# A change to a kernel

A Trainium2 kernel in Tile for eight cores. Each change is traced through the code before it is run; then its result is given, and at the end why.

## The inputs

From the reference program:

~~~python
kernel_name = 'mk_sandwich_d1_jaxref_r8_b0f2b5'
~~~

The reference program's inputs, by name, type and shape, before any split over the cores:

~~~text
L0_attn_x: bfloat16 [8, 256, 256]
L0_attn_Wq: bfloat16 [256, 256]
L0_attn_Wk: bfloat16 [256, 64]
L0_attn_Wv: bfloat16 [256, 64]
L0_attn_Wo: bfloat16 [256, 256]
L0_attn_b_out: bfloat16 [256]
L0_ffn_w_router: bfloat16 [8, 256]
L0_ffn_wg: bfloat16 [8, 640, 256]
L0_ffn_wu: bfloat16 [8, 640, 256]
L0_ffn_wd: bfloat16 [8, 256, 640]
L0_ffn_sg: bfloat16 [2, 640, 256]
L0_ffn_su: bfloat16 [2, 640, 256]
L0_ffn_sd: bfloat16 [2, 256, 640]
~~~

## The kernel

This version passes the check below.

~~~python
import numpy as np
import concourse.bass as bass
from concourse import mybir
F32 = mybir.dt.float32
BF = mybir.dt.bfloat16
H16 = mybir.dt.float16
ACT = mybir.ActivationFunctionType
ALU = mybir.AluOpType
AX = mybir.AxisListType
T, D, NH, NG, HD = 256, 256, 32, 8, 8
E, I = 8, 640
PMAX = 60000.0
HOLD = 16
FALLBACK = True
SCALE = 1.0 / np.sqrt(8.0)
NEG = -1.0e30
def input_shard_spec():
    return {"L0_attn_x": (("core_a", "core_b", "hbm"), None, None)}
def _consts():
    h = np.zeros((128, 1664), np.float32)
    h[:, 0:128] = np.eye(128)
    inv = 1.0 / 10000.0 ** (np.arange(0, HD, 2, dtype=np.float32) / HD)
    fr = np.outer(np.arange(T, dtype=np.float32), inv)
    p = np.arange(128)
    h[:, 128:128 + T] = np.cos(fr).T[p % 4]
    h[:, 128 + T:128 + 2 * T] = np.sin(fr).T[p % 4] * np.where(p % 8 < 4, -1.0, 1.0)[:, None]
    for k in range(4):
        h[:, 640 + 128 * k:768 + 128 * k] = ((p % 32) // 8 == k)[:, None]
        h[:, 1152 + 128 * k:1280 + 128 * k] = (p // 32 == k)[:, None]
    sel = np.zeros((128, 4, 128), np.float32)
    for j in range(4):
        for g in range(4):
            for d in range(8):
                sel[32 * g + 8 * j + d, j, 32 * g + d] = 1.0
    f = np.zeros((128, 142), np.float32)
    f[:, 0:128] = np.eye(128)
    for k in range(4):
        f[:, 128 + k] = (p % 32) // 8 == k
    f[:, 132] = p % 32 != 8
    f[:, 133] = -1.0 * (p % 32 == 8)
    for k in range(4):
        f[:, 134 + k] = p // 32 == k
    for tb in range(2):
        f[:, 138 + tb] = 1.0 / ((p + 128 * tb) * 2.0 ** -7 + 2.0 ** -14)
    b = np.zeros((128, 256), np.float32)
    b[:, 0:128] = np.where(p[None, :] > p[:, None], NEG, 0.0)
    b[:, 128:] = np.eye(128)
    return h, sel.reshape(128, 512), f, b
def kernel(tc, ins, outs):
    nc = tc.nc
    x_d = ins["L0_attn_x"]
    h_np, sel_np, f_np, b_np = _consts()
    import ml_dtypes
    ch_d = nc.inline_tensor(h_np.astype(np.float16), name="ch16")
    cs_d = nc.inline_tensor(sel_np.astype(np.float16), name="csel")
    cf_d = nc.inline_tensor(f_np, name="cf32")
    cb_d = nc.inline_tensor(b_np.astype(ml_dtypes.bfloat16), name="cbf")
    SYNC = mybir.DependencyInfo(mybir.DependencyClass.Sync, mybir.DependencyReason.DATA)
    with tc.sbuf_pool(name="w", bufs=1) as wp, tc.sbuf_pool(name="wk", bufs=3) as wk, \
            tc.psum_pool(name="ps", bufs=3) as ps:
        BUFS = {"s2": 3, "ms": 1, "pv": 1}
        def P(shape, dt, tag):
            return ps.tile(shape, dt, tag=tag, name=tag, bufs=BUFS[tag])
        def S2():
            return P([128, 2, 512], F32, "s2")
        MANUAL = {mybir.EngineType.PE, mybir.EngineType.Activation, mybir.EngineType.DVE, mybir.EngineType.Pool}
        msched = tc.manual_schedule(engines=MANUAL)
        msched.__enter__()
        res = wp.tile([128, 2, D + 2], BF, name="res")
        wz = wp.tile([128, 512], H16, name="wz")
        nc.vector.memset(wz[:], 0.0)
        wbank = P([128, 512], F32, "pv")
        def warm(n, bank=wbank[:]):
            for _ in range(n):
                nc.tensor.matmul(bank, lhsT=wz[:, 0:128], rhs=wz[:, 0:bank.shape[1]], start=True, stop=True, skip_group_check=True)
        x_sb = wp.tile([128, 2, D], BF, name="x_sb")
        wq = wp.tile([128, 2, 256], BF, name="wq")
        wkk = wp.tile([128, 2, 64], BF, name="wkk")
        wv = wp.tile([128, 2, 64], BF, name="wv")
        ch = wp.tile([128, 640], H16, name="ch")
        cm = wp.tile([128, 2, 4, 128], H16, name="cm")
        cf = wp.tile([128, f_np.shape[1]], F32, name="cf")
        cb = wp.tile([128, 256], BF, name="cb")
        cs = wp.tile([128, 4, 128], H16, name="cs")
        wo = wp.tile([128, 2, 256], BF, name="wo")
        bo = wp.tile([128, 256], BF, name="bo")
        wr = wp.tile([8, 256], BF, name="wr")
        nc.sync.dma_start(out=x_sb[:, 0, :], in_=x_d[0, 0:128])
        nc.scalar.dma_start(out=wkk[:], in_=ins["L0_attn_Wk"].rearrange("(k p) c -> p k c", p=128))
        nc.sync.dma_start(out=wq[:], in_=ins["L0_attn_Wq"].rearrange("(k p) c -> p k c", p=128))
        nc.scalar.dma_start(out=ch[:], in_=ch_d[:, 0:640])
        nc.sync.dma_start(out=x_sb[:, 1, :], in_=x_d[0, 128:256])
        nc.scalar.dma_start(out=cm[:].rearrange("p a j t -> p (a j t)"), in_=ch_d[:, 640:1664])
        nc.sync.dma_start(out=wv[:], in_=ins["L0_attn_Wv"].rearrange("(k p) c -> p k c", p=128))
        def late_loads():
            nc.gpsimd.dma_start(out=wo[:], in_=ins["L0_attn_Wo"].rearrange("(k p) c -> p k c", p=128))
            nc.gpsimd.dma_start(out=bo[:], in_=ins["L0_attn_b_out"].rearrange("(o c) -> o c", o=1).broadcast_to([128, 256]))
            nc.gpsimd.dma_start(out=cf[:], in_=cf_d[:, :])
            nc.gpsimd.dma_start(out=cb[:], in_=cb_d[:, :])
            nc.gpsimd.dma_start(out=wr[:], in_=ins["L0_ffn_w_router"][:, :])
            nc.gpsimd.dma_start(out=cs[:].rearrange("p j m -> p (j m)"), in_=cs_d[:, :])
        identh = ch[:, 0:128]
        cosT = ch[:, 128:128 + T]
        sinT = ch[:, 128 + T:128 + 2 * T]
        ident32 = cf[:, 0:128]
        lo = cf[:, 138:140]
        maskb = cb[:, 0:128]
        identb = cb[:, 128:256]
        nc.scalar.preload_act_table(ACT.Exp)
        nhalf = wp.tile([128, 2], F32, name="nhalf")
        nc.gpsimd.memset(nhalf[:], -0.5)
        eps = wp.tile([128, 1], F32, name="eps")
        nc.gpsimd.memset(eps[:], 1e-5)
        econ = wp.tile([128, 8], F32, name="econ")
        nc.gpsimd.memset(econ[:], float(np.exp(1.0)))
        va = wp.tile([128, 2, NG, 9], H16, name="va")
        nc.gpsimd.memset(va[:, :, :, 8:9], 1.0)
        onec = wp.tile([128, 1], BF, name="onec")
        nc.gpsimd.memset(res[:, 1, D:D + 2], 0.0)
        nc.gpsimd.memset(onec[:], 1.0)
        rank = wp.tile([128, 8], F32, name="rank")
        for e in range(8):
            nc.gpsimd.memset(rank[:, e:e + 1], float(8 - e))
        warm(8)
        tri = wp.tile([128, 512], H16, name="tri")
        nc.gpsimd.memset(tri[:], 1.0)
        nc.gpsimd.affine_select(out=tri[:], in_=tri[:], pattern=[[0, 4], [1, 128]], compare_op=ALU.is_ge,
                                fill=0.0, base=0, channel_multiplier=-1)
        neg = wp.tile([128, 128], H16, name="neg")
        nc.gpsimd.memset(neg[:], 0.0)
        nc.gpsimd.affine_select(out=neg[:], in_=neg[:], pattern=[[1, 128]], compare_op=ALU.is_ge,
                                fill=-60000.0, base=0, channel_multiplier=-1)
        def ln_stats(src, name, keep=None):
            pool = wk if keep is None else wp
            mv = pool.tile([128, 2], F32, name=f"{name}mv{keep}")
            ve = pool.tile([128, 1], F32, name=f"{name}ve{keep}")
            rs = wk.tile([128, 1], F32, name=name + "rs")
            st = wk.tile([128, 6], F32, name=name + "st")
            first = nc.vector.bn_stats(out=st[:], in_=src)
            nc.vector.bn_aggr(out=mv[:], in_=st[:])
            nc.vector.tensor_scalar_add(out=ve[:], in0=mv[:, 1:2], scalar1=1e-5)
            nc.gpsimd.tensor_tensor(out=rs[:], in0=ve[:], in1=nhalf[:, 0:1], op=ALU.pow)
            lve[name] = ve
            if keep is not None:
                xmv[keep], xve[keep] = mv, ve
            return mv, rs, first
        xmv, xve, lve = {}, {}, {}
        wqk = wp.tile([128, 2, 2, 2, 256], BF, name="wqk")
        xnT = wp.tile([128, 2, T], H16, name="xnT")
        v1 = wq[:].rearrange("p k (h d) -> p k h d", d=8)
        kv = wkk[:].rearrange("p k (g d) -> p k g d", d=8)
        v2 = wqk[:, :, 1, 0, :].rearrange("p k (h d) -> p k h d", d=8)
        def ln1_apply(b, mv, rs):
            xn = wk.tile([128, D], H16, name="xn")
            nc.vector.tensor_scalar(out=xn[:], in0=x_sb[:, b, :], scalar1=mv[:, 0:1], scalar2=rs[:],
                                    op0=ALU.subtract, op1=ALU.mult)
            return xn
        def ln1_transpose(b, xn):
            tp = P([128, 2, 128], H16, "ms")
            for k in range(2):
                nc.tensor.transpose(tp[:, k, :], xn[:, 128 * k:128 * k + 128], identh)
            nc.scalar.copy(out=xnT[:, :, 128 * b:128 * b + 128], in_=tp[:])
        mv0, rs0, gate = ln_stats(x_sb[:, 0, :], "l1", 0)
        for k in range(2):
            wka = wqk[:, k, 0, 1, :].rearrange("p (g j d) -> p g j d", g=8, j=4)
            wkr = wqk[:, k, 1, 1, :].rearrange("p (g j d) -> p g j d", g=8, j=4)
            nc.vector.tensor_copy(out=wka, in_=kv[:, k].unsqueeze(2).broadcast_to([128, 8, 4, 8]))
            nc.gpsimd.tensor_copy(out=wkr[:, :, :, 0:4], in_=kv[:, k, :, 4:8].unsqueeze(2).broadcast_to([128, 8, 4, 4]))
            nc.gpsimd.tensor_copy(out=wkr[:, :, :, 4:8], in_=kv[:, k, :, 0:4].unsqueeze(2).broadcast_to([128, 8, 4, 4]))
        nc.scalar.copy(out=v2[:, :, :, 0:4], in_=v1[:, :, :, 4:8])
        nc.scalar.copy(out=v2[:, :, :, 4:8], in_=v1[:, :, :, 0:4])
        xn0 = ln1_apply(0, mv0, rs0)
        ln1_transpose(0, xn0)
        warm(1)
        xc = wp.tile([128, 2, D], F32, name="xc")
        mv1, rs1, _ = ln_stats(x_sb[:, 1, :], "l1", 1)
        xn1 = ln1_apply(1, mv1, rs1)
        late_loads()
        def tload(shape, name, src):
            t_ = wp.tile(shape, BF, name=name)
            i_ = nc.sync.dma_start_transpose(out=t_[:], in_=src)
            tc.add_manual_dep(i_.ins, gate.ins.name, SYNC, reason="weights after the first loads")
            return t_
        tiles = {}
        for kind, nm, e2 in [("g", "s", 0), ("u", "s", 0), ("g", "w", 0), ("u", "w", 0), ("g", "w", 1), ("u", "w", 1),
                             ("g", "w", 2), ("u", "w", 2), ("d", "s", 0), ("d", "w", 0), ("d", "w", 1), ("g", "w", 3), ("u", "w", 3),
                             ("d", "w", 2), ("d", "w", 3)]:
            src = ins[f"L0_ffn_{nm}{kind}"][2 * e2:2 * e2 + 2]
            if kind == "d":
                t_ = tload([128, 5, 2 * D], f"{nm}{kind}{e2}", src.rearrange("e h i -> (e h) i"))
            else:
                t_ = tload([128, 2, 2 * I], f"{nm}{kind}{e2}", src.rearrange("e i h -> (e i) h"))
            tiles[nm, e2, kind] = t_
        ffw = [tuple(tiles[nm, e2, k] for k in "gud") + (q,) for nm, e2 in [("s", 0)] + [("w", e) for e in range(4)] for q in range(2)]
        qk = wp.tile([128, 2, 2, T], H16, name="qk")
        qbd = wp.tile([128, 2, 4, T], H16, name="qbd")
        kg = wp.tile([128, 2, 4, T], H16, name="kg")
        def project_pe(b, between=None):
            tsl = slice(128 * b, 128 * b + 128)
            if b == 0:
                half = S2()
                pr = [[P([128, 256], F32, "pv")[:], S2()[:, 0, 0:256]], [half[:, 0, 0:256], half[:, 1, 0:256]]]
            else:
                a_, r_ = P([128, 2, 256], F32, "ms"), S2()[:, 0, :].rearrange("p (c n) -> p c n", c=2)
                pr = [[a_[:, c], r_[:, c]] for c in range(2)]
            for i, (c, ar) in enumerate([(0, 1), (0, 0), (1, 1), (1, 0)] if b == 0 else [(0, 1), (1, 1), (0, 0), (1, 0)]):
                if i == 3 and between:
                    between()
                for q in range(2):
                    for k in range(2):
                        w_ = wq[:, k, 128 * c:128 * c + 128] if (ar, q) == (0, 0) else wqk[:, k, ar, q, 128 * c:128 * c + 128]
                        nc.tensor.matmul(pr[c][ar][:, 128 * q:128 * q + 128], lhsT=w_, rhs=xnT[:, k, tsl], start=(k == 0), stop=(k == 1))
            if b == 0:
                return [[z.rearrange("p (q t) -> p q t", q=2) for z in y] for y in pr]
            return [[a_[:].rearrange("p c (q t) -> p (c q) t", q=2), r_.rearrange("p c (q t) -> p (c q) t", q=2)]]
        def rotary(b, pr, h0, h1):
            tsl = slice(128 * b, 128 * b + 128)
            n = 2 * (h1 - h0)
            r16 = wk.tile([128, 4, 128], H16, name="r16") if b == 0 else r16b
            if b == 0:
                nc.scalar.copy(out=r16[:, 0:n], in_=pr[h0][1])
            t1 = wk.tile([128, 4, 128], H16, name="t1")
            nc.vector.tensor_tensor(out=t1[:, 0:n], in0=pr[h0][0],
                                    in1=cosT[:, tsl].unsqueeze(1).broadcast_to([128, n, 128]), op=ALU.mult)
            t2 = wk.tile([128, 4, 128], H16, name="t2")
            nc.vector.tensor_tensor(out=t2[:, 0:n], in0=r16[:, 0:n], in1=sinT[:, tsl].unsqueeze(1).broadcast_to([128, n, 128]),
                                    op=ALU.mult)
            nc.vector.tensor_tensor(out=qk[:, :, h0:h1, tsl].rearrange("p q c t -> p c q t"),
                                    in0=t1[:, 0:n].rearrange("p (c q) t -> p c q t", q=2),
                                    in1=t2[:, 0:n].rearrange("p (c q) t -> p c q t", q=2), op=ALU.add)
        def spread(b, hf, parts=(0, 1)):
            tsl = slice(128 * b, 128 * b + 128)
            for g2 in parts:
                eng = nc.gpsimd if (b, hf, g2) == (0, 1, 1) else nc.vector
                eng.tensor_tensor(out=kg[:, hf, 2 * g2:2 * g2 + 2, tsl],
                                        in0=qk[:, 1, hf, tsl].unsqueeze(1).broadcast_to([128, 2, 128]),
                                        in1=cm[:, 1, 2 * g2:2 * g2 + 2], op=ALU.mult)
                if g2 == 0:
                    nc.vector.tensor_tensor(out=qbd[:, hf, :, tsl], in0=qk[:, 0, hf, tsl].unsqueeze(1).broadcast_to([128, 4, 128]),
                                            in1=cm[:, 0], op=ALU.mult)
        def project_v(bank):
            v = bank[:, 384:512].rearrange("p (b c) -> p b c", b=2)
            for b in range(2):
                for k in range(2):
                    nc.tensor.matmul(v[:, b, :], lhsT=xnT[:, k, 128 * b:128 * b + 128], rhs=wv[:, k, :], start=(k == 0), stop=(k == 1))
            nc.scalar.copy(out=va[:, :, :, 0:8], in_=v[:].rearrange("p b (g d) -> p b g d", d=8))
        pr0 = project_pe(0)
        rotary(0, pr0, 0, 1)
        spread(0, 0)
        ln1_transpose(1, xn1)
        rotary(0, pr0, 1, 2)
        spread(0, 1)
        ctxT = wp.tile([128, 2, T], H16, name="ctxT")
        x1 = wp.tile([128, 2, D], F32, name="x1")
        xloT = wp.tile([128, 2, T], H16, name="xloT")
        xbT = wp.tile([128, 2, T], BF, name="xbT")
        every = wp.tile([128, 2, 8, D + 2], BF, name="every")
        okt = wp.tile([128, 2, NH], BF, name="okt")
        comb = wp.tile([128, 2, 8], F32, name="comb")
        sca = wp.tile([128, 2, 8], F32, name="sca")
        wrT = wp.tile([128, 2, 8], BF, name="wrT")
        acc = wp.tile([128, 2, D], F32, name="acc")
        st4 = wp.tile([128, 2, 6], F32, name="st4")
        jobs = [[(0, u // 4, u % 4, 0), (0, (u + 1) // 4, (u + 1) % 4, 0)] for u in range(0, 8, 2)]
        jobs += [[(1, u // 4, u % 4, 0), (1, u // 4, u % 4, 1)] for u in range(8)]
        pts, pvt = {}, {}
        EARLY = (2, 3)
        def S(i, go=True, part=(0, 1)):
            if part[0] == 0:
                pts[i] = S2()
            st = pts[i]
            if i in EARLY:
                for z, (tb, hf, gg, sb) in enumerate(jobs[i]):
                    if sb == tb:
                        nc.tensor.matmul(st[:, z, :], lhsT=identh, rhs=neg[:].unsqueeze(1).broadcast_to([128, 4, 128]),
                                         start=True, stop=False, skip_group_check=True)
            for z in part:
                tb, hf, gg, sb = jobs[i][z]
                nc.tensor.matmul(st[:, z, :], lhsT=kg[:, hf, gg, 128 * sb:128 * sb + 128],
                                 rhs=qbd[:, hf, :, 128 * tb:128 * tb + 128], start=i not in EARLY or sb != tb, stop=True, skip_group_check=True)
            if go and part[-1] == 1:
                X(i)
        def X(i):
            pt = wk.tile([128, 2, 512], H16, name="pt", bufs=6)
            nc.scalar.activation(out=pt[:], in_=pts[i][:], func=ACT.Exp, scale=float(SCALE))
            pts[i] = pt
        def M(i):
            if i in EARLY:
                return
            pt = pts[i]
            z0 = 0 if jobs[i][0][0] == 0 else 1
            if i in (8, 10, 11):
                nc.vector.tensor_tensor(out=pt[:, 1, :], in0=pt[:, 1, :], in1=tri[:], op=ALU.mult)
                return
            sel = pt[:, z0:2, :].rearrange("p z (j t) -> p (z j) t", j=4)
            if i in (1, 2, 3):
                sel = pt[:, 1, :].rearrange("p (j t) -> p j t", j=4)
                nc.vector.tensor_tensor(out=pt[:, 0, :], in0=pt[:, 0, :], in1=tri[:], op=ALU.mult)
                z0 = 1
            nc.gpsimd.affine_select(out=sel, in_=sel, pattern=[[0, 4 * (2 - z0)], [1, 128]], compare_op=ALU.is_ge,
                                    fill=0.0, base=0, channel_multiplier=-1)
        def fill(n):
            idle = S2()
            for _ in range(n):
                nc.tensor.matmul(idle[:, 0, :], lhsT=wz[:, 0:128], rhs=wz[:], start=True, stop=True, skip_group_check=True)
        def V(i):
            pt = pts[i]
            for z, (tb, hf, gg, sb) in enumerate(jobs[i]):
                if sb != tb:
                    continue
                if tb == 0:
                    if (0, gg // 2) not in pvt:
                        pvt[0, gg // 2] = P([128, 2, 8, 9], F32, "pv" if gg // 2 else "ms")
                elif 1 not in pvt:
                    pvt[1] = P([128, NH, 9], F32, "pv")
                for j in range(4):
                    o = pvt[1][:, 16 * hf + 4 * gg + j, :] if tb else pvt[0, gg // 2][:, hf, 4 * (gg % 2) + j, :]
                    for s2 in range(tb + 1):
                        nc.tensor.matmul(o, lhsT=pt[:, s2 if tb else z, 128 * j:128 * j + 128],
                                         rhs=va[:, s2, 4 * hf + gg, :], start=(s2 == 0), stop=(s2 == tb))
        def step(g, n=1):
            for _ in range(n):
                next(g, None)
        def check(tb, rc):
            hi = wk.tile([128, NH], F32, name="hi")
            nc.vector.tensor_scalar(out=hi[:], in0=rc[:], scalar1=1.0 / PMAX, scalar2=None, op0=ALU.is_ge)
            nc.vector.scalar_tensor_tensor(out=okt[:, tb, :], in0=rc[:], scalar=lo[:, tb:tb + 1], in1=hi[:],
                                           op0=ALU.is_le, op1=ALU.mult)
        def transpose_router():
            wrp = P([128, 2, 8], BF, "pv")
            for k in range(2):
                nc.tensor.transpose(wrp[:, k, :], wr[:, 128 * k:128 * k + 128], identb[0:8, 0:8])
            nc.vector.tensor_copy(out=wrT[:], in_=wrp[:])
        def add_bias():
            ao = P([128, D], F32, "ms")
            nc.tensor.matmul(ao[:], lhsT=identh, rhs=bo[:], start=True, stop=False, skip_group_check=True)
            return ao
        def post(tb, pv):
            tsl = slice(128 * tb, 128 * tb + 128)
            rc = wk.tile([128, NH], F32, name="rc")
            ctx = wk.tile([128, NH, 8], H16, name="ctx")
            if tb == 0:
                rq, cq = (z.rearrange("p (a b h) d -> p a b h d", a=2, b=2) for z in (rc[:].unsqueeze(2), ctx[:]))
                for b in range(2):
                    nc.vector.reciprocal(out=rq[:, :, b], in_=pv[b][:, :, :, 8:9])
                    for a in range(2):
                        nc.vector.tensor_tensor(out=cq[:, a, b], in0=pv[b][:, a, :, 0:8],
                                                in1=rq[:, a, b].broadcast_to([128, 8, 8]), op=ALU.mult)
                    if b == 0:
                        yield
                ao = add_bias()
                yield
            else:
                nc.vector.reciprocal(out=rc[:], in_=pv[:, :, 8])
                nc.vector.tensor_tensor(out=ctx[:], in0=pv[:, :, 0:8], in1=rc[:].unsqueeze(2).broadcast_to([128, NH, 8]), op=ALU.mult)
                yield
            if tb == 0:
                cp = P([128, 2, 128], H16, "pv")
            else:
                cp = P([128, 2, 128], H16, "ms")
            for k in range(2):
                nc.tensor.transpose(cp[:, k, :], ctx[:].rearrange("p h d -> p (h d)")[:, 128 * k:128 * k + 128], identh)
            if tb == 0:
                nc.vector.tensor_copy(out=ctxT[:, :, tsl], in_=cp[:])
            else:
                nc.scalar.copy(out=ctxT[:, :, tsl], in_=cp[:])
            yield
            if tb == 1:
                ao = add_bias()
            for k in range(2):
                nc.tensor.matmul(ao[:], lhsT=ctxT[:, k, tsl], rhs=wo[:, k, :], start=False, stop=(k == 1), skip_group_check=True)
            yield
            mv, rs, _ = ln_stats(ao[:], "l2")
            xa = wk.tile([128, D], F32, name="xa")
            cov2 = wk.tile([128, 1], F32, name="cov2")
            nc.vector.scalar_tensor_tensor(out=xa[:], in0=ao[:], scalar=2.0 / D, in1=xc[:, tb, :], op0=ALU.mult, op1=ALU.mult,
                                           accum_out=cov2[:])
            t3 = wk.tile([128, 1], F32, name="t3")
            nc.vector.reciprocal(out=t3[:], in_=lve["l2"][:])
            nc.vector.scalar_tensor_tensor(out=t3[:], in0=t3[:], scalar=mv[:, 1:2], in1=xve[tb][:], op0=ALU.mult, op1=ALU.add)
            yield
            v3 = wk.tile([128, 1], F32, name="v3")
            nc.vector.scalar_tensor_tensor(out=v3[:], in0=cov2[:], scalar=rs[:], in1=t3[:], op0=ALU.mult, op1=ALU.add)
            rs3 = wk.tile([128, 1], F32, name="rs3")
            nc.gpsimd.tensor_tensor(out=rs3[:], in0=v3[:], in1=nhalf[:, 0:1], op=ALU.pow)
            nc.vector.scalar_tensor_tensor(out=x1[:, tb, :], in0=ao[:], scalar=rs[:], in1=x_sb[:, tb, :], op0=ALU.mult, op1=ALU.add)
            sh = wk.tile([128, 1], F32, name="sh")
            nc.vector.tensor_tensor(out=sh[:], in0=mv[:, 0:1], in1=rs[:], op=ALU.mult)
            xm = wk.tile([128, 1], F32, name="xm")
            nc.vector.tensor_tensor(out=xm[:], in0=sh[:], in1=xmv[tb][:, 0:1], op=ALU.add)
            yield
            def norm(dt):
                xnf = wk.tile([128, D], dt, name="xnf" if dt == F32 else "xnb")
                nc.vector.tensor_scalar(out=xnf[:], in0=x1[:, tb, :], scalar1=xm[:], scalar2=rs3[:],
                                        op0=ALU.subtract, op1=ALU.mult)
                return xnf
            def turn(xn, dt, ident, tag="ms"):
                xp = P([128, 2, 128], dt, tag)
                for k in range(2):
                    nc.tensor.transpose(xp[:, k, :], xn[:, 128 * k:128 * k + 128], ident)
                return xp
            xnb = norm(BF)
            yield
            xp = turn(xnb, BF, identb)
            (nc.vector.tensor_copy if tb == 0 else nc.scalar.copy)(out=xbT[:, :, tsl], in_=xp[:])
            xnf = norm(F32)
            xlo = wk.tile([128, D], H16, name="xlo")
            nc.gpsimd.tensor_tensor(out=xlo[:], in0=xnf[:], in1=xnb[:], op=ALU.subtract)
            yield
            xp = turn(xlo, H16, identh)
            nc.scalar.copy(out=xloT[:, :, tsl], in_=xp[:])
            yield
            lg = P([128, 8], F32, "ms" if tb else "pv")[:]
            for i, part in enumerate((xbT, xloT)):
                for k in range(2):
                    nc.tensor.matmul(lg, lhsT=part[:, k, tsl], rhs=wrT[:, k, :], start=(i + k == 0), stop=(i + k == 2))
            nl = wk.tile([128, 8], F32, name="nl")
            nc.vector.tensor_scalar_mul(out=nl[:], in0=lg, scalar1=-1.0)
            nc.gpsimd.tensor_tensor(out=sca[:, tb, :], in0=econ[:], in1=nl[:], op=ALU.pow)
            yield
            nc.vector.tensor_scalar(out=x1[:, tb, :], in0=x1[:, tb, :], scalar1=sh[:], scalar2=None, op0=ALU.subtract)
            check(tb, rc)
        def router():
            sc = wk.tile([128, 2, 8], F32, name="sc")
            nc.vector.tensor_scalar_add(out=sc[:], in0=sca[:], scalar1=1.0)
            nc.vector.reciprocal(out=sc[:], in_=sc[:])
            cur = sc
            sels = []
            for r in range(2):
                mx = wk.tile([128, 2], F32, name="mx")
                nc.vector.reduce_max(out=mx[:], in_=cur[:], axis=AX.X)
                eq = wk.tile([128, 2, 8], F32, name="eq")
                nc.vector.tensor_tensor(out=eq[:], in0=cur[:], in1=mx[:].unsqueeze(2).broadcast_to([128, 2, 8]), op=ALU.is_equal)
                yield
                nc.vector.tensor_tensor(out=eq[:], in0=eq[:], in1=rank[:].unsqueeze(1).broadcast_to([128, 2, 8]), op=ALU.mult)
                k1 = wk.tile([128, 2], F32, name="k1")
                nc.vector.reduce_max(out=k1[:], in_=eq[:], axis=AX.X)
                oh = wk.tile([128, 2, 8], F32, name="oh")
                nc.vector.tensor_tensor(out=oh[:], in0=eq[:], in1=k1[:].unsqueeze(2).broadcast_to([128, 2, 8]), op=ALU.is_equal)
                sels.append((mx, oh))
                yield
                if r == 0:
                    cur = wk.tile([128, 2, 8], F32, name="cur2")
                    nc.vector.scalar_tensor_tensor(out=cur[:], in0=oh[:], scalar=-4.0, in1=sc[:], op0=ALU.mult, op1=ALU.add)
            tot = wk.tile([128, 2], F32, name="tot")
            nc.vector.tensor_tensor(out=tot[:], in0=sels[0][0][:], in1=sels[1][0][:], op=ALU.add)
            nc.vector.reciprocal(out=tot[:], in_=tot[:])
            sel = wk.tile([128, 2, 8], F32, name="sel")
            nc.vector.tensor_tensor(out=sel[:], in0=sels[0][1][:], in1=sels[1][1][:], op=ALU.add)
            yield
            nc.vector.tensor_tensor(out=sel[:], in0=sel[:], in1=sc[:], op=ALU.mult)
            nc.vector.tensor_tensor(out=comb[:], in0=sel[:], in1=tot[:].unsqueeze(2).broadcast_to([128, 2, 8]), op=ALU.mult)
        ORDER = [(0, 0), (1, 0), (2, 0), (3, 0), (0, 1), (1, 1), (2, 1), (4, 0), (3, 1), (4, 1)]
        def ffn(order, hooks={}):
            act = {}
            chunks = [(tb, 2 * p + q, c) for p, tb in order for q in range(2) for c in range(5)]
            pend = []
            seen = []
            tails = []
            def down(tb, n, late=None):
                if n == 0:
                    return
                ns = (0, 1) if n == 1 else (n,)
                y = P([128, D], F32, "ms" if n > 1 and len(seen) % 2 else "pv")
                seen.append(n)
                for m in ns:
                    _, _, dT, q = ffw[m]
                    for c in range(5):
                        nc.tensor.matmul(y[:], lhsT=act[tb, m, c], rhs=dT[:, c, D * q:D * q + D],
                                         start=(m == ns[0] and c == 0), stop=(m == n and c == 4))
                def add(cols=slice(0, D)):
                    if n == 1:
                        nc.scalar.copy(out=acc[:, tb, :], in_=y[:])
                    else:
                        nc.vector.scalar_tensor_tensor(out=acc[:, tb, cols], in0=y[:, cols], scalar=comb[:, tb, n - 2:n - 1],
                                                       in1=acc[:, tb, cols], op0=ALU.mult, op1=ALU.add)
                    if n == 9:
                        tails.append(final[0](tb))
                if late is None:
                    add()
                else:
                    late.append(add)
            def gate_up(grp, s_, gu, m):
                a_ = wk.tile([128, 512], BF, name="act", bufs=20)
                nc.vector.tensor_tensor(out=a_[:, 0:m], in0=s_[:, 0:m], in1=gu[:, 1, 0:m], op=ALU.mult)
                for z, key in enumerate(grp):
                    act[key] = a_[:, 128 * z:128 * z + 128]
            prev = None
            for i in list(range(0, len(chunks) - 4, 4)) + [len(chunks) - 4, len(chunks) - 2]:
                gu = S2()
                grp = chunks[i:i + (4 if i < len(chunks) - 4 else 2)]
                for z, (tb, n, c) in enumerate(grp):
                    gT, uT, _, q = ffw[n]
                    for a, w in ((0, gT), (1, uT)):
                        for k in range(2):
                            nc.tensor.matmul(gu[:, a, 128 * z:128 * z + 128], lhsT=w[:, k, I * q + 128 * c:I * q + 128 * c + 128],
                                             rhs=xbT[:, k, 128 * tb:128 * tb + 128], start=(k == 0), stop=(k == 1))
                m = 128 * len(grp)
                s_ = wk.tile([128, 512], BF, name="silu")
                nc.scalar.activation(out=s_[:, 0:m], in_=gu[:, 0, 0:m], func=ACT.Silu)
                if prev:
                    gate_up(*prev)
                for t_ in tails:
                    step(t_)
                if i in hooks:
                    hooks[i]()
                if i < len(chunks) - 4 and pend and (i >= 4 * HOLD or i >= 28 and pend[0][1] < 2):
                    if i >= 4 * HOLD:
                        pend.sort()
                    for _ in range(2 if len(pend) > 1 else 1):
                        down(*pend.pop(0))
                if prev:
                    for tb, n, c in prev[0]:
                        if c == 4:
                            pend.append((tb, n))
                prev = (grp, s_, gu, m)
                yield
            nc.scalar.preload_act_table(ACT.Sqrt)
            late = []
            for key in pend:
                down(*key, late)
            gate_up(*prev)
            for add in late[:-1]:
                add()
            for add in late[-1:]:
                add(slice(0, 128))
                add(slice(128, 256))
            tb, n, c = prev[0][-1]
            for h in range(2):
                y = S2()[:, 0, 0:128]
                cols = slice(128 * h, 128 * h + 128)
                for c in range(5):
                    nc.tensor.matmul(y, lhsT=act[tb, n, c], rhs=ffw[n][2][:, c, D * ffw[n][3] + 128 * h:D * ffw[n][3] + 128 * h + 128],
                                     start=(c == 0), stop=(c == 4))
                nc.vector.scalar_tensor_tensor(out=acc[:, tb, cols], in0=y, scalar=comb[:, tb, n - 2:n - 1],
                                               in1=acc[:, tb, cols], op0=ALU.mult, op1=ALU.add)
            for h in range(2):
                nc.vector.bn_stats(out=st4[:, h, :], in_=acc[:, tb, 128 * h:128 * h + 128])
            tails.append(final[0](tb))
            for t_ in tails:
                for _ in t_:
                    pass
        final = [None]
        def exchange(every, res, f):
            with tc.collective(replica_groups=[list(range(8))], shared_outs=[every[:]], sems=5) as cc:
                def fin(tb):
                    u = wk.tile([128, D], F32, name="u")
                    if tb == 0:
                        mv, rs, _ = ln_stats(acc[:, tb, :], "l4")
                    else:
                        mv = wk.tile([128, 2], F32, name="l4mv")
                        rs = wk.tile([128, 1], F32, name="l4sd")
                        nc.vector.bn_aggr(out=mv[:], in_=st4[:])
                        nc.scalar.activation(out=rs[:], in_=mv[:, 1:2], func=ACT.Sqrt, bias=eps[:])
                    nc.vector.tensor_scalar(out=u[:], in0=acc[:, tb, :], scalar1=mv[:, 0:1], scalar2=None, op0=ALU.subtract)
                    if tb:
                        nc.vector.reciprocal(out=rs[:], in_=rs[:])
                    yield
                    nc.vector.scalar_tensor_tensor(out=res[:, tb, 0:D], in0=u[:], scalar=rs[:], in1=x1[:, tb, :],
                                                   op0=ALU.mult, op1=ALU.add)
                    parts = [slice(32 * z, 32 * z + 32) for z in range(4)] if tb else [slice(0, 128)]
                    for z, rows in enumerate(parts):
                        cc.remote_dma_broadcast_einops(every[rows, tb], res[rows, tb, :], remote_sem=cc.sems[tb + z], repeat="R p f -> S p R f")
                    for z, rows in enumerate(parts):
                        cc.wait_inc(cc.sems[tb + z], 16, acquire=[every[rows, tb]])
                        (nc.scalar if z % 2 else nc.sync).dma_start(out=outs[0].rearrange("r (b p) d -> b p r d", p=128)[tb, rows],
                                                                    in_=every[rows, tb, :, 0:D])
                final[0] = fin
                for _ in f:
                    pass
        pr1 = project_pe(1, lambda: S(0, False))
        r16b = wk.tile([128, 4, 128], H16, name="r16b", bufs=1)
        nc.scalar.copy(out=r16b[:], in_=pr1[0][1])
        X(0)
        rotary(1, pr1, 0, 2)
        spread(1, 0)
        S(1)
        busy = P([128, 512], F32, "pv")
        project_v(busy)
        M(0)
        S(2)
        M(1)
        S(3)
        V(0)
        transpose_router()
        V(2)
        halves = [pvt[0, 0], None]
        p0 = post(0, halves)
        step(p0)
        S(4)
        V(1)
        V(3)
        halves[1] = pvt[0, 1]
        S(5)
        step(p0)
        spread(1, 1, (0,))
        step(p0)
        S(6)
        M(4)
        spread(1, 1, (1,))
        step(p0)
        S(7)
        nc.vector.tensor_scalar(out=xc[:, 0, :], in0=x_sb[:, 0, :], scalar1=xmv[0][:, 0:1], scalar2=None, op0=ALU.subtract)
        M(5)
        step(p0)
        M(6)
        S(8)
        step(p0)
        V(4)
        V(5)
        S(9)
        S(10)
        step(p0)
        M(7)
        M(8)
        V(6)
        S(11)
        M(9)
        step(p0)
        nc.scalar.preload_act_table(ACT.Silu)
        V(7)
        V(8)
        M(10)
        nc.vector.tensor_scalar(out=xc[:, 1, :], in0=x_sb[:, 1, :], scalar1=xmv[1][:, 0:1], scalar2=None, op0=ALU.subtract)
        f = ffn(ORDER, {32: lambda: step(p1)})
        step(f)
        V(9)
        V(10)
        M(11)
        step(f)
        V(11)
        p1 = post(1, pvt[1])
        step(p1)
        step(p0)
        step(f)
        ro = router()
        for k, (n1, n0, nr) in enumerate([(0, 0, 0), (1, 0, 0), (1, 1, 0), (1, 0, 0), (2, 0, 0), (0, 0, 0), (0, 0, 0),
                                          (1, 1, 0), (1, 0, 0), (1, 0, 0), (0, 0, 1), (0, 0, 1), (0, 0, 2), (0, 0, 2)]):
            step(p0, n0)
            step(p1, n1)
            step(ro, nr)
            step(f)
        okf = wp.tile([128, 1], F32, name="okf")
        nc.vector.reduce_sum(out=okf[:], in_=okt[:].rearrange("p a b -> p (a b)"), axis=AX.X)
        nc.vector.tensor_scalar(out=res[:, 0, D:D + 2], in0=okf[:].broadcast_to([128, 2]), scalar1=float(2 * NH), scalar2=None,
                                op0=ALU.not_equal)
        exchange(every, res, f)
        anyb = wp.tile([128, 1], BF, name="anyb")
        nc.vector.reduce_max(out=anyb[:], in_=every[:, 0, :, D], axis=AX.X)
        okp = P([1, 1], F32, "ms")
        nc.tensor.matmul(okp[:], lhsT=anyb[:], rhs=onec[:], start=True, stop=True)
        bad = wp.tile([1, 1], mybir.dt.int32, name="bad")
        nc.vector.tensor_copy(out=bad[:], in_=okp[:])
        msched.__exit__(None, None, None)
        def safe_attention(tb, kaug, pv):
            tsl = slice(128 * tb, 128 * tb + 128)
            nj = 4 if tb == 0 else 2
            for hf in range(2):
                mt = wp.tile([128, 4, 128], BF, name=f"m{tb}{hf}")
                nc.gpsimd.memset(mt[:], 0.0)
                for gg in range(4):
                    rows = slice(32 * gg, 32 * gg + 32)
                    for j0 in range(0, 4, nj):
                        s_ = S2()[:, 0, :].rearrange("p (j s) -> p j s", j=nj)
                        nc.tensor.matmul(s_[:, :, 128 * tb:128 * tb + 128], lhsT=identb,
                                         rhs=maskb.unsqueeze(1).broadcast_to([128, nj, 128]),
                                         start=True, stop=True, skip_group_check=True)
                        for jj in range(nj):
                            nc.tensor.matmul(s_[:, jj, :], lhsT=qbd[rows, hf, j0 + jj, tsl], rhs=qk[rows, 1, hf, 0:512 // nj],
                                             start=False, stop=True, skip_group_check=True)
                        nc.vector.reduce_max(out=mt[:, j0:j0 + nj, 32 * gg + 8], in_=s_, axis=AX.X)
                rp = P([128, 4, 128], F32, "ms")
                for j in range(4):
                    nc.tensor.matmul(rp[:, j, :], lhsT=cs[:, j, :], rhs=qk[:, 0, hf, tsl], start=True, stop=False)
                    nc.tensor.matmul(rp[:, j, :], lhsT=mt[:, j, :], rhs=identb, start=False, stop=True)
                qa = wk.tile([128, 4, 128], H16, name="qa", bufs=1)
                nc.scalar.copy(out=qa[:], in_=rp[:])
                for gg in range(4):
                    rows = slice(32 * gg, 32 * gg + 32)
                    pts = []
                    for sb in range(tb + 1):
                        st = S2()
                        nc.tensor.matmul(st[:, 0, :], lhsT=kaug[rows, hf, 128 * sb:128 * sb + 128], rhs=qa[rows],
                                         start=True, stop=True)
                        pt = wk.tile([128, 4, 128], H16, name="spt", bufs=3)
                        nc.scalar.activation(out=pt[:], in_=st[:, 0, :].rearrange("p (j t) -> p j t", j=4), func=ACT.Exp, scale=float(SCALE))
                        if sb == tb:
                            nc.gpsimd.affine_select(out=pt[:], in_=pt[:], pattern=[[0, 4], [1, 128]], compare_op=ALU.is_ge,
                                                    fill=0.0, base=0, channel_multiplier=-1)
                        pts.append(pt)
                    for j in range(4):
                        h = 16 * hf + 4 * gg + j
                        for sb in range(tb + 1):
                            nc.tensor.matmul(pv[:, h, :], lhsT=pts[sb][:, j, :], rhs=va[:, sb, 4 * hf + gg, :],
                                             start=(sb == 0), stop=(sb == tb))
        if FALLBACK:
            unsafe = nc.values_load(bad[0:1, 0:1], min_val=0, max_val=128)
            with tc.If(unsafe > 0, preferred_fallthrough_block=False, name="unsafe"):
                kaug = wp.tile([128, 2, T], H16, name="kaug")
                nc.vector.tensor_scalar(out=kaug[:], in0=qk[:, 1], scalar1=cf[:, 132:133], scalar2=cf[:, 133:134],
                                        op0=ALU.mult, op1=ALU.add)
                for tb in range(2):
                    pv = P([128, NH, 9], F32, "pv")
                    safe_attention(tb, kaug, pv)
                    halves = [pv[:].rearrange("p (a b h) d -> p a b h d", a=2, b=2)[:, :, b] for b in range(2)]
                    for _ in post(tb, pv if tb else halves):
                        pass
                res2 = wp.tile([128, 2, D + 2], BF, name="res2")
                nc.vector.memset(res2[:, :, D:D + 2], 0.0)
                every2 = wp.tile([128, 2, 8, D + 2], BF, name="every2")
                for _ in router():
                    pass
                exchange(every2, res2, ffn(ORDER))
~~~

## The check

Each version is built for the chip and then run in the instruction-level simulator with its race detector on. The run must end, and the outputs must be finite and agree with the reference within bounds. A version can fail by a data race, a semaphore race, a deadlock, NaN or inf, wrong values, a read of memory that it has not written, or a refusal by the build. The simulator fills memory that was never written with NaN and refuses most reads of bytes that still belong to an earlier tile. Tile gives a tile its slot at its first write; tiles of one tag take their slots in the order in which the code first writes them, while other ready work may be reordered; a deadlock over slots is found when the kernel is built.

## Change 1, to the kernel above

~~~diff
--- before.py
+++ after.py
@@ -138,8 +138,8 @@
             st = wk.tile([128, 6], F32, name=name + "st")
             first = nc.vector.bn_stats(out=st[:], in_=src)
             nc.vector.bn_aggr(out=mv[:], in_=st[:])
+            nc.gpsimd.scalar_tensor_tensor(out=rs[:], in0=mv[:, 1:2], scalar=1e-5, in1=nhalf[:, 0:1], op0=ALU.add, op1=ALU.pow)
             nc.vector.tensor_scalar_add(out=ve[:], in0=mv[:, 1:2], scalar1=1e-5)
-            nc.gpsimd.tensor_tensor(out=rs[:], in0=ve[:], in1=nhalf[:, 0:1], op=ALU.pow)
             lve[name] = ve
             if keep is not None:
                 xmv[keep], xve[keep] = mv, ve
@@ -330,7 +330,7 @@
             wrp = P([128, 2, 8], BF, "pv")
             for k in range(2):
                 nc.tensor.transpose(wrp[:, k, :], wr[:, 128 * k:128 * k + 128], identb[0:8, 0:8])
-            nc.vector.tensor_copy(out=wrT[:], in_=wrp[:])
+            nc.gpsimd.tensor_copy(out=wrT[:], in_=wrp[:])
         def add_bias():
             ao = P([128, D], F32, "ms")
             nc.tensor.matmul(ao[:], lhsT=identh, rhs=bo[:], start=True, stop=False, skip_group_check=True)
~~~

### Trace

1. The diff has two hunks.
   - Hunk 1, in `ln_stats`: `rs` is now written by `nc.gpsimd.scalar_tensor_tensor(out=rs[:], in0=mv[:, 1:2], scalar=1e-5, in1=nhalf[:, 0:1], op0=ALU.add, op1=ALU.pow)`. This stands before the `tensor_scalar_add` that writes `ve`, and the old `tensor_tensor` pow on `ve` is gone. Buffers: `mv` [128,2], `rs` and `ve` [128,1], `nhalf` [128,2], all F32 in SBUF.
   - Hunk 2, in `transpose_router`: the copy of `wrp` into `wrT` moves from `nc.vector` to `nc.gpsimd`. Buffers: `wrp`, tag "pv", [128,2,8] BF; `wrT`, SBUF, BF.

2. Hunk 1, values. The old code formed ve = var + 1e-5, then rs = ve ** -0.5. The new form computes (in0 op0 scalar) op1 in1 = (mv[:,1] + 1e-5) ** nhalf. `nhalf` is filled with -0.5 by `nc.gpsimd.memset(nhalf[:], -0.5)` before the first `ln_stats`. The operand order matches uses such as `scalar_tensor_tensor(out=x1..., in0=ao, scalar=rs, in1=x_sb, op0=mult, op1=add)`, which is ao*rs + x. The result is therefore the same number up to rounding.

3. Hunk 1, order. `mv` is written by `bn_aggr` on the Vector engine and now read by Pool. Tile derives this read-after-write from tile accesses and emits the semaphore. `mv` is either a `wp` tile (keep 0 or 1) or a `wk` tile with three buffers; its release depends on all accessors, so the Pool read is covered too. `rs` is read by `ln1_apply`, `post` and `fin` after the Pool write, as before.

4. Hunk 1, slots. Does moving the first write of `rs` ahead of the first write of `ve` alter slot order within a tag? The tags differ (`l1rs` against `l1ve...`), so each tag keeps its own sequence. `ve` is still written before `lve["l2"]` is read by `reciprocal` and before `xve[tb]` is read in `post`. No wait cycle follows.

5. Hunk 1, legality on Pool. The operands are SBUF only, [128,1] F32. `pow` on Pool is already exercised by `rs3` and `sca`. Whether `scalar_tensor_tensor` is accepted for Pool is not stated by the Trainium skill; the old code used it on Vector only. This remains an uncertainty rather than a demonstrated fault.

6. Hunk 2, the source. `wrp = P([128, 2, 8], BF, "pv")`, and `P` is `ps.tile(...)` with `ps` from `tc.psum_pool(name="ps", bufs=3)`. The two `nc.tensor.transpose(wrp[:, k, :], ...)` calls write it on PE. So `wrp` is a PSUM tile, as a TensorE output has to be.

7. Hunk 2, the engine. The copy is issued explicitly as `nc.gpsimd.tensor_copy(out=wrT[:], in_=wrp[:])`. It is not `nc.any`, so no choice of engine can divert it. The Trainium skill's page on PSUM says that GpSimd has no PSUM read or write port, and that a GpSimd operation with a PSUM operand fails the back end's verifier.

8. Could the line be dead or conditional? `transpose_router()` is called unconditionally between `V(0)` and `V(2)` in the main path, so the instruction is traced on every build. Do other Pool instructions in the kernel read PSUM? `late_loads` uses DMA into SBUF; `affine_select` acts on `pt`, `tri`, `neg`; `spread` reads `qk`, `cm`; `xlo` reads `xnf`, `xnb`; `sca` reads `econ`, `nl`, where `nl` is first brought out of PSUM by `nc.vector.tensor_scalar_mul`. No other printed Pool operand is in PSUM, so this copy is the first to cross that rule.

9. Remaining matters in hunk 2. `wrT` would still be written before the `lg` matmuls read it, and tag "pv" with one buffer would merely be released by Pool instead of Vector. Neither ordering nor slots adds another fault.

10. Weighing: hunk 1 is equivalent in value and ordered by tracked dependencies, with only the Pool form of its instruction left open, and that too would end in a refusal. Hunk 2 gives Pool a PSUM source on every build, before any simulated instruction runs. The forecast is a refusal by the build, on the operand `wrp` of the Pool copy.

Verdict before the run: the build refuses it (chance of passing: 3 in 100).

### Result

The version was refused by the build.

~~~text
ValueError: I-173: Engine Pool is invalid for TensorScalarPtr instruction. Must be DVE. A scalar_tensor_tensor runs only on the Vector engine (DVE), and the compiler refuses the program. Use nc.vector.scalar_tensor_tensor
~~~

## Trying a fix

The message names engine Pool and a TensorScalarPtr instruction, and says that `scalar_tensor_tensor` runs only on the Vector engine. The only such call on `nc.gpsimd` is hunk 1's line in `ln_stats`, the form that step 5 left open; the forecast named the other hunk. The first call, for `x_sb[:, 0, :]`, already traces it, long before `transpose_router()`. A repair has to form (mv[:, 1:2] + 1e-5) ** -0.5 without that instruction. Two `tensor_tensor` operations on Pool, an add of `eps` and a pow by `nhalf`, keep `rs` on Pool and independent of `ve`, as the change wanted; the Vector form would put the power on Vector. The fault of steps 6 to 8 still waits behind it: Pool would read the PSUM tile `wrp`. ScalarE can read PSUM and also relieves Vector, so that copy goes there.

~~~diff
--- before.py
+++ after.py
@@ -139,5 +139,6 @@
             first = nc.vector.bn_stats(out=st[:], in_=src)
             nc.vector.bn_aggr(out=mv[:], in_=st[:])
-            nc.gpsimd.scalar_tensor_tensor(out=rs[:], in0=mv[:, 1:2], scalar=1e-5, in1=nhalf[:, 0:1], op0=ALU.add, op1=ALU.pow)
+            nc.gpsimd.tensor_tensor(out=rs[:], in0=mv[:, 1:2], in1=eps[:], op=ALU.add)
+            nc.gpsimd.tensor_tensor(out=rs[:], in0=rs[:], in1=nhalf[:, 0:1], op=ALU.pow)
             nc.vector.tensor_scalar_add(out=ve[:], in0=mv[:, 1:2], scalar1=1e-5)
             lve[name] = ve
@@ -331,5 +332,5 @@
             for k in range(2):
                 nc.tensor.transpose(wrp[:, k, :], wr[:, 128 * k:128 * k + 128], identb[0:8, 0:8])
-            nc.gpsimd.tensor_copy(out=wrT[:], in_=wrp[:])
+            nc.scalar.copy(out=wrT[:], in_=wrp[:])
         def add_bias():
             ao = P([128, D], F32, "ms")
~~~

Pool then runs only `tensor_tensor` forms that the kernel already uses there, and `eps` holds 1e-5 before the first `ln_stats`. The in-place power reads the same partitions that the add wrote, and Tile tracks it. `wrp` is read by ScalarE, as `xp` is elsewhere. The copy waits only for transposes whose inputs need scores and exponentials issued earlier, so the single "pv" slot should close no cycle. The moved place in the ScalarE queue is the small remaining risk. Chance of passing: 94 in 100.

The patched version passed the check.

The pass confirms that the refused instruction is gone and that both edits build and run; the patched version was not run on a chip. It cures the fault, but gives up the one-instruction fusion and Pool for the `wrT` copy, whose edit no run tested alone. Two forecast phrases are off: `ALU.add` is new among Pool's `tensor_tensor` operations, and the transposes' inputs are the loads `wr` and `cb`, not "scores and exponentials".

## Why change 1 failed

The instruction decides here, before values, order or memory: the build's own message limits a `scalar_tensor_tensor` to the Vector engine. Before the change Vector did the addition into `ve`, and Pool ran the power as a `tensor_tensor`, which it accepts. The copy out of PSUM broke a second rule, from the PSUM page that step 7 cites, but the message does not report it, and no run tried that copy alone.

On a chip. The build refuses this version, so no program exists and nothing reaches a chip.

The trace in hindsight. The kind of failure was right, but the cause put first was not the one reported. Step 10 is false in "on the operand `wrp` of the Pool copy": the refusal is for the first hunk's instruction. Step 5 came nearest and left its form open; the result settles that doubt. Steps 6 to 8 rest on a real rule, and the patched version mends that copy as well, so its pass does not show whether the copy alone would have been refused.

To carry over. When a change moves or fuses work onto Pool, check that Pool accepts the instruction itself, not only its ALU operation and operand memory: `pow` passes there as `tensor_tensor` but is refused as `scalar_tensor_tensor`.
